# A change to a kernel

A Trainium2 kernel in raw Bass. Each change is traced through the code before it is run; then its result is given, and at the end why.

## The inputs

The reference program's inputs, by name, type and shape:

~~~text
x: float32 [128, 64, 128]
ctx_1024: float32 [128, 64, 128]
mask_BxS2_bf1: bool [128, 64]
L0_attn_W_qkv: float32 [3072, 128]
L0_attn_b_qkv: float32 [3072]
L0_attn_W_o: float32 [128, 1024]
L0_attn_b_o: float32 [128]
L0_xattn_Wq: float32 [128, 128]
L0_xattn_bq: float32 [128]
L0_xattn_Wk: float32 [128, 128]
L0_xattn_bk: float32 [128]
L0_xattn_Wv: float32 [128, 128]
L0_xattn_bv: float32 [128]
L0_xattn_Wo: float32 [128, 128]
L0_xattn_bo: float32 [128]
L0_ffn_weight: float32 [128, 128]
L0_ffn_ln_gamma: float32 [128]
L0_ffn_ln_beta: float32 [128]
L1_attn_W_basis: float32 [64, 128]
L1_attn_W_v: float32 [128, 128]
L1_attn_b_v: float32 [128]
L1_attn_W_o: float32 [128, 128]
L1_attn_b_o: float32 [128]
L1_xattn_ln_x_g: float32 [128]
L1_xattn_ln_x_b: float32 [128]
L1_xattn_ln_l_g: float32 [128]
L1_xattn_ln_l_b: float32 [128]
L1_xattn_qn_g: float32 [64]
L1_xattn_kn_g: float32 [64]
L1_xattn_Wq: float32 [128, 1024]
L1_xattn_Wkv: float32 [128, 2048]
L1_xattn_Wout: float32 [1024, 128]
L1_xattn_bout: float32 [128]
L1_ffn_Wg: float32 [8, 128]
L1_ffn_We: float32 [8, 128, 128]
L1_ffn_be: float32 [8, 128]
~~~

## The kernel

This version passes the check below. Parts that the changes do not touch are left out, as marked.

~~~python
from contextlib import ExitStack
import numpy as np
import concourse.bass as bass
from concourse import mybir
F32, F16, U32, U8 = mybir.dt.float32, mybir.dt.float16, mybir.dt.uint32, mybir.dt.uint8
ALU = mybir.AluOpType
ACT = mybir.ActivationFunctionType
AX = mybir.AxisListType
P = 128
B, S, D = 128, 64, 128
NH, DH = 16, 64
NP = NH // 2
INNER = NH * DH
TILES = 4
G = B * S // (TILES * P)
GT = TILES * P
# ... lines 17 to 19 left out
R = 64
# ... lines 21 to 39 left out
    at, out = 0, {}
# ... lines 41 to 49 left out
    def __init__(self, sem, per, lead=0):
        self.sem, self.per, self.lead = sem, per, lead
    def at(self, g, n):
        return g * self.per + (n + self.lead)
class Chain:
    def __init__(self, eng, sem):
        self.eng, self.sem, self.n = eng, sem, 0
# ... lines 57 to 63 left out
def decoder(nc, x, ctx_t, ctx, mask_t, weights_a, weights_b, weights_ab, be, consts, consts16, out):
# ... lines 65 to 68 left out
    with ExitStack() as stack:
# ... lines 70 to 75 left out
        pa = ps("pa", [P, 1024])
        pb = ps("pb", [P, 1024])
        pc = ps("pc", [P, 1024])
        pd = ps("pd", [P, 512])
        pe_ = ps("pe", [P, 512])
# ... lines 81 to 86 left out
        def w(name, a=0, b=None):
            c, buffer = ((ACOL, wts) if name in ACOL else (BCOL, wts) if name in BCOL else (ABCOL, wts_ab))
            c = c[name]
            return buffer[:, c.start + a:c.start + b if b is not None else c.stop]
# ... lines 91 to 93 left out
        ident = k("ident")
        state = sb("state", [P, G * GT])
        fstat = sb("fstat", [P, G * 2 * TILES])
        qblk = sb("qblk", [P, NP, 2, GT])
        kt = sb("kt", [P, NP, GT])
        v = sb("v", [P, 2, INNER])
        st = sb("st", [P, 2, 1024])
        zt = sb("zt", [P, NP, GT])
        pblk = sb("pblk", [P, NH, 2, S])
# ... lines 103 to 106 left out
        res = sb("res", [P, TILES, D])
# ... lines 108 to 120 left out
        def tiny(*shape):
            n = int(np.prod(shape))
            a = small[:, used[0]:used[0] + n]
            used[0] += n
            names = "abc"[:len(shape)]
            if len(shape) > 1:
                a = a.rearrange(f"p ({' '.join(names)}) -> p {' '.join(names)}", **dict(zip(names[1:], shape[1:])))
            return a
        ssq, lnv, rms = tiny(TILES), tiny(TILES), tiny(TILES)
        mx, sm, rs = tiny(2, NH), tiny(2, NH), tiny(2, NH)
        stats, mv = tiny(TILES, 6), tiny(TILES, 2)
        statsx, mvx = tiny(TILES, 6), tiny(TILES, 2)
        lnx, rstdx = tiny(TILES), tiny(TILES)
# ... lines 134 to 140 stand in the diff
        mqs = tiny(4)
        rz = tiny(NP, 2)
        rk = tiny(4, NH)
        rkl = tiny(4, NH)
        gqk = tiny(1)
        ffs = tiny(8)
        lg = tiny(TILES, E8)
        top = tiny(TILES, E8)
        topi = tiny(TILES, E8)
        selc = tiny(TILES, E8)
        selc2 = tiny(TILES, E8)
        cw = tiny(TILES, E8)
        p1, p2 = tiny(TILES), tiny(TILES)
        ix = tiny(TILES, 2)
# ... lines 155 to 161 left out
        latt, cwt, tl = kq[0:R, 0:GT], kq[0:E8, GT:2 * GT], kq[:, 2 * GT:3 * GT]
        x4 = kq[:, 3 * GT:4 * GT].rearrange("p (t c) -> p t c", c=D)
        cn = kq[:, 4 * GT:5 * GT].rearrange("p (t c) -> p t c", c=D)
        v1, z1 = kq[:, 5 * GT:6 * GT], kq[:, 6 * GT:7 * GT]
        s1, p1t = stx[:, 0:GT], stx[:, GT:2 * GT]
        x3, x5, x6 = x1, x_in, zx
        ztf = zt[:, :, :].rearrange("p a n -> p (a n)")
# ... lines 169 to 175 stand in the diff
        sqk = [pflat[:, 512 * i:512 * i + 512] for i in range(2)]
        def flat(a):
            return a[:, :, :].rearrange("p t c -> p (t c)")
        def hview(a, n=S):
            return a.rearrange("p (h n) -> p h n", n=n)
        def over(a, n):
            return a.unsqueeze(2).broadcast_to([a.shape[0], a.shape[1], n])
# ... lines 183 to 211 left out
        x3_stat, x3_rstd, x3_ready, x3_turned, x3t_ready, x3b_ready = (
            sig("x3_stat"), sig("x3_rstd"), sig("x3_ready"), sig("x3_turned"), sig("x3t_ready"), sig("x3b_ready"))
        lat_made, lat_kept, v1_made, v1_kept = sig("lat_made"), sig("lat_kept"), sig("v1_made"), sig("v1_kept")
# ... lines 215 to 220 left out
        yq_made, yq_squared, yq_sum, yq_root, yq_scaled, yq_turned, yq_a, yq_v = (
            sig("yq_made", TILES), sig("yq_squared", TILES), sig("yq_sum", TILES), sig("yq_root", TILES),
            sig("yq_scaled", TILES), sig("yq_turned", TILES), sig("yq_a", TILES), sig("yq_v", TILES))
# ... lines 224 to 227 left out
        yv_made, yv_kept, ys_made, ys_scaled, yp_ready, yl_made, yl_inv, yz_made, yz_kept, yo_made = (
# ... lines 229 to 273 left out
        def _(pe):
# ... lines 275 to 280 left out
            def pass_a(a, x):
                def context():
                    pe.wait_ge(c_loaded.sem, c_loaded.at(x, 16))
                    ctxt = flat(c_in)
                    pe.matmul(pc[:, 512:1024], w("xk"), ctxt, start=True, stop=True).then_inc(kx_made.sem, 1)
# ... lines 286 to 297 left out
                def queries_x():
                    pe.wait_ge(x1t_ready.sem, x1t_ready.at(x, 1))
                    pe.matmul(pe_[:, :], w("xq"), tx[:, :], start=True, stop=True).then_inc(qx_made.sem, 1)
# ... lines 301 to 436 left out
            def pass_b(m, n):
                def turn_xn():
                    pe.wait_ge(xn_ready.sem, xn_ready.at(n, 1))
                    if m is not None:
                        pe.wait_ge(cn_kept.sem, cn_kept.at(n, 0))
                    turn(pe_, nrm, xn_turned)
                def quantised():
                    pe.wait_ge(xq_ready.sem, xq_ready.at(n, 1))
                    pe.wait_ge(between.sem, 1)
                    for t in range(TILES):
                        last = pe.matmul(pe_[:, t * P:(t + 1) * P], tT[:, t * P:(t + 1) * P], wq[:, :],
                                         start=True, stop=True)
                    last.then_inc(f_made.sem, 1)
                def turn_x3():
                    pe.wait_ge(x3_ready.sem, x3_ready.at(n, 1))
                    turn(pe_, x3, x3_turned)
                def latents_1():
                    pe.wait_ge(x3t_ready.sem, x3t_ready.at(n, 1))
                    pe.matmul(pe_[0:R, :], w("basis"), tT[:, :], start=True, stop=True).then_inc(lat_made.sem, 1)
                def values_1():
                    pe.wait_ge(lat_kept.sem, lat_kept.at(n, 1))
                    for t in range(TILES):
                        last = pe.matmul(pe_[:, t * P:(t + 1) * P], tT[:, t * P:(t + 1) * P], w("v1"),
                                         start=True, stop=True)
                    last.then_inc(v1_made.sem, 1)
                def scores_1():
                    pe.wait_ge(v1_kept.sem, v1_kept.at(n, 1))
                    pe.matmul(pe_[:, :], ident16, causal_1, start=True, stop=False, skip_group_check=True)
                    for t in range(TILES):
                        a = slice(t * P, (t + 1) * P)
                        last = pe.matmul(pe_[:, a], latt[:, a], latt[:, a], start=False, stop=(t == TILES - 1),
                                         skip_group_check=True)
                    last.then_inc(s1_made.sem, 1)
                def turn_p1():
                    pe.wait_ge(p1_ready.sem, p1_ready.at(n, 1))
                    for t in range(TILES):
                        last = pe.transpose(pe_[:, t * P:(t + 1) * P], s1[:, t * P:(t + 1) * P], ident)
                    last.then_inc(p1_turned.sem, 1)
                def attend_1():
                    pe.wait_ge(p1t_ready.sem, p1t_ready.at(n, 1))
                    for t in range(TILES):
                        last = pe.matmul(pe_[:, t * P:(t + 1) * P], v1[:, t * P:(t + 1) * P],
                                         p1t[:, t * P:(t + 1) * P], start=True, stop=True)
                    last.then_inc(z1_made.sem, 1)
                def project_1():
                    pe.wait_ge(z1_kept.sem, z1_kept.at(n, 1))
                    for t in range(TILES):
                        last = pe.matmul(pe_[:, t * P:(t + 1) * P], z1[:, t * P:(t + 1) * P], w("o1"),
                                         start=True, stop=True)
                    last.then_inc(o1_made.sem, 1)
                def turn_ln():
                    pe.wait_ge(ln_ready.sem, ln_ready.at(n, 1))
                    turn(pe_, nrm, ln_turned)
                def turn_cn():
                    pe.wait_ge(cn_ready.sem, cn_ready.at(n, 1))
                    pe.wait_ge(ln_kept.sem, ln_kept.at(n, 1))
                    turn(pe_, cn, cn_turned)
                def queries(t):
                    dst = (pa, pc)[t % 2]
                    if t == 0:
# ... lines 497 to 530 stand in the diff
                    pe.matmul(pd[row:row + 32, :], k("sel", 32 * (u % 2), 32 * (u % 2) + 32), sqk[u % 2],
                              start=(u % 2 == 0), stop=(u % 2 == 1), skip_group_check=True).then_inc(yk_summed.sem, 1)
                def turn_sums(c):
                    pe.wait_ge(yk_sum_kept.sem, yk_sum_kept.at(m, c + 1))
                    for i in range(4):
# ... lines 536 to 542 stand in the diff
                                         w("yv", 512 * h, 512 * h + 512), start=True, stop=True)
                    last.then_inc(yv_made.sem, 1)
# ... lines 545 to 551 stand in the diff
                        last = pe.matmul(pc[:, P * p:P * p + P], kt[:, p, at:at + P],
                                         qblk[:, p, :, S * b:S * b + S], start=True, stop=True)
                    last.then_inc(ys_made.sem, 1)
                def attend_y(b):
                    pe.wait_ge(yp_ready.sem, yp_ready.at(m, b + 1))
                    pr = hview(st[:, b % 2, :])
                    if b % 4 == 0:
                        pe.wait_ge(yk_mean.sem, yk_mean.at(m, b // 4 + 1))
                    if b >= 1:
                        pe.wait_ge(yl_inv.sem, yl_inv.at(m, b))
                    for e in range(2):
                        last = pe.matmul(pd[S * e:S * e + S, :], k("ones", 0, S), pr[:, e:NH:2, :],
# ... lines 564 to 566 left out
                    if b >= 1:
                        pe.wait_ge(yz_kept.sem, yz_kept.at(m, b))
                    for p in range(NP):
                        last = pe.matmul(pb[:, P * p:P * p + P], v[:, b % 2, P * p:P * p + P],
                                         st[:, b % 2, P * p:P * p + P], start=True, stop=True)
                    last.then_inc(yz_made.sem, 1)
                def project_y(t):
                    if t == 0:
                        pe.wait_ge(yv_kept.sem, yv_kept.at(m, SEQ))
                    pe.wait_ge(yz_kept.sem, yz_kept.at(m, 2 * t + 2))
                    for p in range(NP):
                        last = pe.matmul(pa[:, t * P:t * P + P], zt[:, p, t * P:t * P + P],
# ... lines 579 to 581 left out
                def gate():
# ... lines 583 to 585 left out
                    for t in range(TILES):
                        last = pe.matmul(pc[:, E8 * t:E8 * t + E8], tx[:, t * P:(t + 1) * P], w("gate"),
                                         start=True, stop=True)
                    last.then_inc(gate_made.sem, 1)
                def experts(t):
                    dst = (pa, pb)[t % 2]
# ... lines 592 to 597 left out
                def expert_bias():
                    pe.wait_ge(cw_ready.sem, cw_ready.at(m, 1))
                    for t in range(TILES):
                        last = pe.transpose(pc[0:E8, 512 + t * P:512 + (t + 1) * P], cw[:, t, :], ident)
                    last.then_inc(cw_turned.sem, 1)
                    pe.wait_ge(cwt_ready.sem, cwt_ready.at(m, 1))
                    for t in range(TILES):
# ... lines 605 to 638 stand in the diff
                            if i == 0:
                                scores_1()
                            if i == 2:
                                turn_p1()
                            if i == 3:
# ... lines 644 to 666 left out
        def _(act):
# ... lines 668 to 670 left out
            def pass_a(a, x):
                own = Chain(act, act_own)
                def rms_root():
                    act.wait_ge(x_loaded.sem, x_loaded.at(a, 16))
                    act.wait_ge(n_turned.sem, n_turned.at(a, 0))
                    for t in range(TILES):
                        last = act.activation(nrm[:, t, :], x_in[:, t, :], ACT.Square, accum_out=ssq[:, t:t + 1])
                    own(last)
                    own(act.activation(lnv, ssq, ACT.Ln, scale=1.0 / D, bias=k("eps0")))
                    act.activation(rms, lnv, ACT.Exp, scale=-0.5).then_inc(rms_ready.sem, 1)
                def keep_q(p):
                    act.wait_ge(q_made.sem, q_made.at(a, p + 1))
                    for e in range(2):
                        r = slice(DH * e, DH * e + DH)
                        last = act.activation(qblk[r, p, e, :], pa[r, 512 * (p % 2):512 * (p % 2) + 512],
                                              ACT.Identity, bias=w("bq0", p, p + 1)[r])
                    last.then_inc(q_kept.sem, 1)
                def exps(t):
                    act.wait_ge(s_shifted.sem, s_shifted.at(a, t + 1))
                    act.activation(st[:, t % 2, :], st[:, t % 2, :], ACT.Exp).then_inc(s_exp.sem, 1)
# ... lines 691 to 698 left out
                def keep_z(t):
                    act.wait_ge(z_made.sem, z_made.at(a, t + 1))
                    act.activation(zta[t % 2].rearrange("p a n -> p (a n)"), pa[:, :],
                                   ACT.Copy).then_inc(z_kept.sem, 1)
                def keep_x1t():
                    act.wait_ge(x1_turned.sem, x1_turned.at(x, 1))
                    act.activation(tx[:, :], pe_[:, :], ACT.Copy).then_inc(x1t_ready.sem, 1)
# ... lines 706 to 711 left out
                def exps_x(t):
                    act.wait_ge(sx_shifted.sem, sx_shifted.at(x, t + 1))
                    act.activation(stx[:, :], stx[:, :], ACT.Exp).then_inc(sx_exp.sem, 1)
                def keep_px(t):
                    act.wait_ge(px_turned.sem, px_turned.at(x, t + 1))
                    act.activation(pt[t % 2][:, 0:4, :].rearrange("p a n -> p (a n)"), pb[:, 0:512],
                                   ACT.Copy).then_inc(px_a.sem, 1)
                def keep_zxt():
                    act.wait_ge(zx_turned.sem, zx_turned.at(x, 1))
                    act.activation(tx[:, :], pe_[:, :], ACT.Copy).then_inc(zxt_ready.sem, 1)
                def root(n, before, eps, log, means, dst, signal):
                    act.wait_ge(before.sem, before.at(n, 1))
                    own(act.activation(log, means[:, :, 1], ACT.Ln, bias=k(eps)))
                    act.activation(dst, log, ACT.Exp, scale=-0.5).then_inc(signal.sem, 1)
# ... lines 726 to 735 left out
                if a is not None:
                    for p in range(5, NP):
                        keep_q(p)
# ... lines 739 to 755 left out
                if x is not None:
                    root(x, r2_ready, "eps5", lnx, mvx, rstdx, rstd2)
                    root(x, stat3, "eps3", lnx, mvx, rstdf, rstd3)
# ... lines 759 to 765 left out
            def pass_b(m, n):
                own = Chain(act, act_own)
                def root(i, before, log, means, dst, signal):
                    act.wait_ge(before.sem, before.at(i, 1))
                    own(act.activation(log, means[:, :, 1], ACT.Ln, bias=k("eps5")))
                    act.activation(dst, log, ACT.Exp, scale=-0.5).then_inc(signal.sem, 1)
                def root_n(before, signal):
                    root(n, before, lnx, mvx, rstdx, signal)
                def keep(dst, src, before, signal, **affine):
                    act.wait_ge(before.sem, before.at(n, 1))
                    act.activation(dst, src, ACT.Identity if affine else ACT.Copy, **affine).then_inc(signal.sem, 1)
                def exp_1():
                    act.wait_ge(s1_shifted.sem, s1_shifted.at(n, 1))
                    act.activation(s1, s1, ACT.Exp, scale=R ** -0.5).then_inc(s1_exp.sem, 1)
                def keep_ln():
                    if m is not None:
                        act.wait_ge(yq_made.sem, yq_made.at(m, TILES))
                    keep(tl, pe_[:, :], ln_turned, ln_kept, scale=w("gl"), bias=w("bl"))
                def keep_cn():
# ... lines 785 to 803 stand in the diff
                    act.activation(st[:, 0, 0:512], pd[:, :], ACT.Copy).then_inc(yk_sum_kept.sem, 1)
                def key_root(c):
                    act.wait_ge(yk_mean.sem, yk_mean.at(m, c + 1))
                    own(act.activation(rkl, rk, ACT.Ln))
                    act.activation(rk, rkl, ACT.Exp, scale=-0.5).then_inc(yk_root.sem, 1)
                def keep_v(b):
                    act.wait_ge(yv_made.sem, yv_made.at(m, b + 1))
                    if b >= 2:
                        act.wait_ge(yz_made.sem, yz_made.at(m, b - 1))
                    act.activation(v[:, b % 2, :], pa[:, :], ACT.Copy).then_inc(yv_kept.sem, 1)
                def exps(b):
                    if b == 0:
                        act.wait_ge(x4b_ready.sem, x4b_ready.at(m, 1))
                    act.wait_ge(ys_scaled.sem, ys_scaled.at(m, b + 1))
                    act.activation(st[:, b % 2, :], st[:, b % 2, :], ACT.Exp,
                                   bias=mbl[:, b:b + 1]).then_inc(yp_ready.sem, 1)
                def inverse(b):
                    act.wait_ge(yl_made.sem, yl_made.at(m, b + 1))
                    if b >= 2:
# ... lines 823 to 857 stand in the diff
                                exp_1()
                            if i == 2:
                                keep(p1t, pe_[:, :], p1_turned, p1t_ready)
                            if i == 3:
                                keep(z1, pe_[:, :], z1_made, z1_kept, bias=w("bv1"))
# ... lines 863 to 866 left out
                        if n is not None and c == 1 and i == 1:
                            root_n(cn_stat, cn_rstd)
                        if n is not None and c == 0 and i == 4:
                            root_n(x4_stat, x4_rstd)
                if m is not None:
                    root(m, x5_stat, lnv, mv, rstd, x5_rstd)
                    act.wait_ge(gap_ready.sem, gap_ready.at(m, 1))
                    act.activation(p2, p2, ACT.Exp).then_inc(gap_exp.sem, 1)
                    act.wait_ge(cw_turned.sem, cw_turned.at(m, 1))
                    act.activation(cwt, pc[0:E8, 512:1024], ACT.Copy).then_inc(cwt_ready.sem, 1)
# ... lines 877 to 883 left out
        def _(pool):
            pool.memset(qblk[:, :, :, :], 0.0)
# ... lines 886 to 890 left out
            def pass_a(a, x):
                own = Chain(pool, pool_own)
                def residual():
                    pool.wait_ge(x_loaded.sem, x_loaded.at(a, 16))
                    pool.wait_ge(stat1.sem, stat1.at(a, 0))
                    pool.tensor_tensor(xb[:, :, :], x_in[:, :, :], tiled(w("ro0"), TILES),
                                       ALU.add).then_inc(xb_ready.sem, 1)
                def residual_x():
                    pool.wait_ge(x1_ready.sem, x1_ready.at(x, 1))
                    pool.wait_ge(r2_ready.sem, r2_ready.at(x, 0))
                    pool.tensor_tensor(xbx[:, :, :], x1[:, :, :], tiled(w("rxo"), TILES),
                                       ALU.add).then_inc(x1b_ready.sem, 1)
                def bias_vx():
                    pool.wait_ge(vx_masked.sem, vx_masked.at(x, 1))
                    pool.tensor_tensor(vdata, vdata, tiled(vbias, SEQ).rearrange("p b (i n) -> p b i n", n=16),
                                       ALU.add).then_inc(vx_ready.sem, 1)
# ... lines 907 to 911 left out
                def ffn_input():
# ... lines 913 to 918 left out
                    for t in range(TILES):
                        last = pool.tensor_scalar(y[:, t, :], x2[:, t, :], mvx[:, t, 0:1], rstdf[:, t:t + 1],
# ... lines 921 to 923 left out
                    pool.tensor_tensor(y[:, :, :], y[:, :, :], tiled(w("rfb"), TILES), ALU.add).then_inc(peak_done.sem, 1)
# ... lines 925 to 943 left out
            pool.partition_all_reduce(ffs[:, 2:3], ffs[:, 0:1], P, bass.bass_isa.ReduceOp.add).then_inc(peak_all.sem, 1)
            def pass_b(m, n):
                own = Chain(pool, pool_own)
                def residual_m():
# ... lines 948 to 952 left out
                    pool.tensor_tensor(xbx[:, :, :], x4, tiled(w("ryo"), TILES), ALU.add).then_inc(x4b_ready.sem, 1)
                def ffn_input():
                    if m is not None:
                        pool.wait_ge(x3_stat.sem, x3_stat.at(n, 0))
# ... lines 957 to 965 left out
                    pool.tensor_tensor(nrm[:, :, :], nrm[:, :, :], tiled(w("rfb"), TILES), ALU.add).then_inc(xn_ready.sem, 1)
                def residual_n():
                    pool.wait_ge(x3_ready.sem, x3_ready.at(n, 1))
                    if m is not None:
# ... lines 970 to 979 stand in the diff
                    pool.tensor_tensor(sqk[0], kt[:, p, :], kt[:, p, :], ALU.mult).then_inc(yk_squared_p.sem, 1)
                def place_latents():
                    pool.wait_ge(ln_kept.sem, ln_kept.at(n, 1))
                    if m is not None:
                        pool.wait_ge(yv_made.sem, yv_made.at(m, SEQ))
                    pool.sem_inc(pool_hold, 1)
                    pool.tensor_copy(kvt[:, :, S:2 * S], hview(tl)).then_inc(lat_placed.sem, 1)
                if n is not None:
# ... lines 988 to 999 stand in the diff
            pass_b(None, 0)
            with pool.Fori(0, G - 1) as g:
                pass_b(g, g + 1)
            pass_b(G - 1, None)
        @block.vector
        def _(dve):
# ... lines 1006 to 1012 left out
            dve.tensor_scalar(maskb[0:S, :], mask8[:, :], -1.0, 1e30, ALU.add, ALU.mult).then_inc(setup.sem, 1)
            def pass_a(a, x):
# ... lines 1015 to 1022 left out
                def norm_apply(n, dst, src, means, root, before, signal):
                    dve.wait_ge(before.sem, before.at(n, 1))
                    for t in range(TILES):
                        last = dve.tensor_scalar(dst[:, t, :], src[:, t, :], means[:, t, 0:1], root[:, t:t + 1],
                                                 ALU.subtract, ALU.mult)
                    last.then_inc(signal.sem, 1)
                def normalise():
                    dve.wait_ge(rms_ready.sem, rms_ready.at(a, 1))
                    dve.tensor_tensor(nrm[:, :, :], x_in[:, :, :], over(rms, D), ALU.mult).then_inc(n_ready.sem, 1)
# ... lines 1032 to 1034 left out
                def keep_k(p):
                    dve.wait_ge(k_made.sem, k_made.at(a, p + 1))
                    dve.tensor_scalar(kt[:, p, :], pc[:, 512 * (p % 2):512 * (p % 2) + 512], w("bk0", p, p + 1), None,
                                      ALU.add).then_inc(k_kept.sem, 1)
                def keep_v(t):
                    dve.wait_ge(v_made.sem, v_made.at(a, t + 1))
                    dve.tensor_tensor(v[:, t % 2, :], pa[:, :], w("rv0"), ALU.add).then_inc(v_kept.sem, 1)
                def shift(t):
                    dve.wait_ge(s_made.sem, s_made.at(a, t + 1))
                    own(dve.tensor_reduce(mx[:, t % 2, :], hview(pc[:, :]), AX.X, ALU.max))
                    if t >= 2:
                        dve.wait_ge(p_ready.sem, p_ready.at(a, t - 1))
                    dve.tensor_tensor(hview(st[:, t % 2, :]), hview(pc[:, :]), over(mx[:, t % 2, :], S),
                                      ALU.subtract).then_inc(s_shifted.sem, 1)
                def sums(t):
# ... lines 1050 to 1053 left out
                    dve.reciprocal(rs[:, t % 2, :], sm[:, t % 2, :]).then_inc(s_norm.sem, 1)
# ... lines 1055 to 1076 left out
                def keep_px(t):
                    dve.wait_ge(px_turned.sem, px_turned.at(x, t + 1))
                    dve.tensor_copy(pt[t % 2][:, 4:8, :].rearrange("p a n -> p (a n)"),
                                    pb[:, 512:1024]).then_inc(px_v.sem, 1)
# ... lines 1081 to 1170 left out
            link(dve.tensor_scalar(wq[:, :], wq[:, :], 12582912.0, None, ALU.add))
            link(dve.tensor_scalar(wq[:, :], wq[:, :], -12582912.0, None, ALU.add))
            dve.tensor_scalar(wq[:, :], wq[:, :], 1.0, -1.0, ALU.min, ALU.max).then_inc(between.sem, 1)
            dve.wait_ge(between.sem, 1)
            def pass_b(m, n):
# ... lines 1176 to 1183 left out
                def norm_apply(i, dst, src, means, root, before, signal):
                    dve.wait_ge(before.sem, before.at(i, 1))
                    for t in range(TILES):
                        last = dve.tensor_scalar(dst[:, t, :], src[:, t, :], means[:, t, 0:1], root[:, t:t + 1],
                                                 ALU.subtract, ALU.mult)
                    last.then_inc(signal.sem, 1)
                def quantise():
                    dve.wait_ge(xn_turned.sem, xn_turned.at(n, 1))
                    own(dve.tensor_scalar(tT[:, :], pe_[:, :], ffs[:, 4:5], QB - 1e-5, ALU.mult, ALU.min))
                    dve.tensor_scalar(tT[:, :], tT[:, :], -QB + 1e-5, None, ALU.max).then_inc(xq_ready.sem, 1)
                def sum_x3():
                    dve.wait_ge(f_made.sem, f_made.at(n, 1))
                    own(dve.scalar_tensor_tensor(flat(res), pe_[:, :], ffs[:, 6:7], flat(x2), ALU.mult, ALU.add))
                    norm_stats(res, statsx, mvx, x3_stat)
                def shift_1():
                    dve.wait_ge(s1_made.sem, s1_made.at(n, 1))
                    own(dve.tensor_reduce(smx, hview(pe_[:, :], P), AX.X, ALU.max))
                    dve.tensor_tensor(hview(s1, P), hview(pe_[:, :], P), over(smx, P),
                                      ALU.subtract).then_inc(s1_shifted.sem, 1)
                def softmax_1():
                    dve.wait_ge(s1_exp.sem, s1_exp.at(n, 1))
                    own(dve.tensor_reduce(smx, hview(s1, P), AX.X, ALU.add))
                    own(dve.reciprocal(smx, smx))
                    dve.tensor_tensor(hview(s1, P), hview(s1, P), over(smx, P), ALU.mult).then_inc(p1_ready.sem, 1)
                def sum_x4():
                    dve.wait_ge(o1_made.sem, o1_made.at(n, 1))
                    dve.wait_ge(x3b_ready.sem, x3b_ready.at(n, 1))
                    own(dve.tensor_tensor(flat(res), pe_[:, :], flat(xb), ALU.add))
                    norm_stats(res, statsx, mvx, x4_stat)
                def make_x4():
                    if m is not None:
                        dve.wait_ge(x4b_ready.sem, x4b_ready.at(m, 1))
                    norm_apply(n, x4, res, mvx, rstdx, x4_rstd, x4_ready)
                    dve.wait_ge(x4_ready.sem, x4_ready.at(n, 1))
# ... lines 1218 to 1237 stand in the diff
                    dve.tensor_tensor(sqk[1], kt[:, p, :], kt[:, p, :], ALU.mult).then_inc(yk_squared_v.sem, 1)
                def key_mean(c):
                    dve.wait_ge(yk_sum_turned.sem, yk_sum_turned.at(m, c + 1))
                    dve.tensor_scalar(rk.rearrange("p b (r n) -> p b r n", n=4),
                                      pd[:, :].rearrange("p (b r n) -> p b r n", b=4, n=32)[:, :, :, 0:4],
                                      1.0 / DH, 1e-16, ALU.mult, ALU.max).then_inc(yk_mean.sem, 1)
                    dve.wait_ge(yk_root.sem, yk_root.at(m, c + 1))
                def scale_s(b):
# ... lines 1246 to 1248 left out
                    dve.tensor_tensor(hview(st[:, b % 2, :]), hview(pc[:, :]), over(rk[:, b % 4, :], S),
                                      ALU.mult).then_inc(ys_scaled.sem, 1)
                def norm_z(b):
                    dve.wait_ge(yl_inv.sem, yl_inv.at(m, b + 1))
                    dve.wait_ge(yz_made.sem, yz_made.at(m, b + 1))
                    for e in range(2):
                        r = slice(DH * e, DH * e + DH)
                        last = dve.tensor_tensor(
                            zt[r, :, S * b:S * b + S],
                            pb[r, :].rearrange("p (a e n) -> p a e n", e=2, n=S)[:, :, e, :],
                            hview(sqk[b % 2][r]), ALU.mult)
                    last.then_inc(yz_kept.sem, 1)
                def mixture():
                    dve.wait_ge(gate_made.sem, gate_made.at(m, 1))
                    own(dve.tensor_copy(lg.rearrange("p t e -> p (t e)"), pc[:, 0:TILES * E8]))
# ... lines 1264 to 1271 left out
                    own(dve.tensor_tensor(selc, tiled(k("iota"), TILES), over(ix[:, :, 0], E8), ALU.is_equal))
                    own(dve.tensor_tensor(selc2, tiled(k("iota"), TILES), over(ix[:, :, 1], E8), ALU.is_equal))
                    dve.wait_ge(gap_exp.sem, gap_exp.at(m, 1))
                    own(dve.tensor_scalar(p1, p2, 1.0, None, ALU.add))
                    own(dve.reciprocal(p1, p1))
                    own(dve.tensor_tensor(ix[:, :, 1], p2, p1, ALU.mult))
                    own(dve.tensor_tensor(selc, selc, over(p1, E8), ALU.mult))
                    own(dve.tensor_tensor(selc2, selc2, over(ix[:, :, 1], E8), ALU.mult))
                    dve.tensor_tensor(cw, selc, selc2, ALU.add).then_inc(cw_ready.sem, 1)
                    dve.wait_ge(cw_ready.sem, cw_ready.at(m, 1))
                    for t in range(TILES):
                        dve.wait_ge(e_made.sem, e_made.at(m, t + 1))
                        dve.tensor_tensor(hview(st[:, t % 2, :], D), hview((pa, pb)[t % 2][:, :], D), over(cw[:, t, :], D),
                                          ALU.mult).then_inc(e_scaled.sem, 1)
# ... lines 1286 to 1308 stand in the diff
                            norm_apply(n, nrm, x4, mvx, rstdx, ln_rstd, ln_ready)
                    if m is not None:
                        key_mean(c)
                    for i in range(5):
# ... lines 1313 to 1322 left out
                        if n is not None and c == 1 and i == 1:
                            dve.wait_ge(cb_loaded.sem, cb_loaded.at(n, 16))
                            norm_stats(c_in, statsx, mvx, cn_stat)
                        if n is not None and c == 1 and i == 2:
                            norm_apply(n, cn, c_in, mvx, rstdx, cn_rstd, cn_ready)
                if m is not None:
                    dve.wait_ge(yo_made.sem, yo_made.at(m, 1))
                    dve.wait_ge(x4b_ready.sem, x4b_ready.at(m, 1))
                    own(dve.tensor_tensor(flat(resx), pa[:, 0:512], flat(xbx), ALU.add))
                    norm_stats(resx, stats, mv, x5_stat)
                    norm_apply(m, x5, resx, mv, rstd, x5_rstd, x5_ready)
# ... lines 1334 to 1337 left out
                    own(dve.tensor_tensor(flat(resx), pd[:, :], flat(x5), ALU.add))
                    own(dve.tensor_tensor(flat(resx), flat(resx), flat(y), ALU.add))
                    norm_stats(resx, stats, mv, x6_stat)
                    dve.wait_ge(stored.sem, stored.at(m, 0))
                    norm_apply(m, x6, resx, mv, rstd, x6_rstd, x6_ready)
# ... lines 1343 to 1350 left out
def constants():
# ... lines 1352 to 1354 left out
    for e in range(2):
        sel[DH * e:DH * e + DH, e] = 1.0
        sel[DH * e:DH * e + DH, 32 + 2 + e] = 1.0
# ... lines 1358 to 1421 left out
~~~

## The check

Each version is built for the chip and then run in the instruction-level simulator with its race detector on. The run must end, and the outputs must be finite and agree with the reference within bounds. A version can fail by a data race, a semaphore race, a deadlock, NaN or inf, wrong values, a read of memory that it has not written, or a refusal by the build. The simulator fills memory that was never written with NaN and refuses most reads of bytes that still belong to an earlier tile.

## Change 1, to the kernel above

~~~diff
--- before.py
+++ after.py
@@ -134,7 +134,7 @@
         mxx, smx = tiny(NH), tiny(TILES)
         rstd, rstdf = tiny(TILES), tiny(TILES)
         fstl = tiny(8)
-        rq = tiny(NH)
+        rq = tiny(2, NH)
         mbl = tiny(SEQ)
         peaks, peak = tiny(2), tiny(2)
         bxqm = tiny(4)
@@ -169,7 +169,6 @@
         zta = [ztf[:, 1024 * i:1024 * i + 1024].rearrange("p (a n) -> p a n", n=P) for i in range(2)]
         pt = [ztf[:, 2048 + 1024 * i:3072 + 1024 * i].rearrange("p (a n) -> p a n", n=P) for i in range(2)]
         pflat = pblk[:, :, :, :].rearrange("p h a n -> p (h a n)")
-        sqt, qs = pflat[:, 0:1024], pflat[:, 1024:2048]
         kvt = vblk[:, :, :, :].rearrange("p b i n -> p (b i n)")[:, 0:SEQ * P].rearrange("p (b n) -> p b n", n=P)
         vdata = vblk[:, :, :, 0:16]
         vbias = fold[:, 0:D]
@@ -497,34 +496,32 @@
                         pe.wait_ge(ln_kept.sem, ln_kept.at(m, 1))
                         pe.wait_ge(e_scaled.sem, e_scaled.at(m, 0))
                     if t >= 2:
-                        pe.wait_ge(yq_scaled.sem, yq_scaled.at(m, t - 1))
+                        pe.wait_ge(yq_a.sem, yq_a.at(m, t - 1))
+                        pe.wait_ge(yq_v.sem, yq_v.at(m, t - 1))
                     for c in range(2):
                         last = pe.matmul(dst[:, 512 * c:512 * c + 512], tl[:, t * P:(t + 1) * P],
                                          w("yq", 512 * c, 512 * c + 512), start=True, stop=True)
                     last.then_inc(yq_made.sem, 1)
                 def turn_q(t):
                     pe.wait_ge(yq_scaled.sem, yq_scaled.at(m, t + 1))
-                    if t >= 1:
-                        pe.wait_ge(yq_a.sem, yq_a.at(m, t))
-                        pe.wait_ge(yq_v.sem, yq_v.at(m, t))
                     for p in range(NP):
-                        last = pe.transpose(pb[:, P * p:P * p + P], qs[:, P * p:P * p + P], ident)
+                        last = pe.transpose((pa, pc)[t % 2][:, P * p:P * p + P], st[:, t % 2, P * p:P * p + P], ident)
                     last.then_inc(yq_turned.sem, 1)
                 def keys(c, p):
                     if p == 0 and c == 0:
-                        pe.wait_ge(yq_a.sem, yq_a.at(m, TILES))
-                        pe.wait_ge(yq_v.sem, yq_v.at(m, TILES))
                         pe.wait_ge(lat_placed.sem, lat_placed.at(m, 1))
                         pe.wait_ge(cn_kept.sem, cn_kept.at(m, 1))
                     if p == 0 and c == 1:
-                        pe.wait_ge(yz_kept.sem, yz_kept.at(m, 4))
+                        pe.wait_ge(ys_scaled.sem, ys_scaled.at(m, 4))
                     if p >= 2:
                         pe.wait_ge(yk_kept.sem, yk_kept.at(m, NP * c + p - 1))
-                    pe.matmul(pb[:, 512 * (p % 2):512 * (p % 2) + 512], w("yk", P * p, P * p + P),
+                    pe.matmul((pb, pc)[c][:, 512 * (p % 2):512 * (p % 2) + 512], w("yk", P * p, P * p + P),
                               kvt[:, 4 * c:4 * c + 4, :], start=True, stop=True).then_inc(yk_made.sem, 1)
                 def key_sums(c, u):
                     if c == 0 and u == 0:
                         pe.wait_ge(x6_stat.sem, x6_stat.at(m, 0))
+                    if c == 1 and u == 0:
+                        pe.wait_ge(yl_inv.sem, yl_inv.at(m, 4))
                     squared = (yk_squared_p, yk_squared_v)[u % 2]
                     pe.wait_ge(squared.sem, squared.at(m, NP // 2 * c + u // 2 + 1))
                     row = 32 * (u // 2)
@@ -536,7 +533,10 @@
                         last = pe.transpose(pd[:, P * i:P * i + P], st[:, 0, P * i:P * i + P], ident)
                     last.then_inc(yk_sum_turned.sem, 1)
                 def values_y(b):
-                    if b >= 1:
+                    if b == 0:
+                        pe.wait_ge(yq_a.sem, yq_a.at(m, TILES - 1))
+                        pe.wait_ge(yq_v.sem, yq_v.at(m, TILES - 1))
+                    else:
                         pe.wait_ge(yv_kept.sem, yv_kept.at(m, b))
                     for h in range(2):
                         last = pe.matmul(pa[:, 512 * h:512 * h + 512], kvt[:, b, :],
@@ -545,7 +545,10 @@
                 def scores_y(b):
                     if b % 4 == 0:
                         pe.wait_ge(yk_kept.sem, yk_kept.at(m, NP * (b // 4) + NP))
-                    if b >= 1:
+                    if b == 0:
+                        pe.wait_ge(yq_a.sem, yq_a.at(m, TILES))
+                        pe.wait_ge(yq_v.sem, yq_v.at(m, TILES))
+                    else:
                         pe.wait_ge(ys_scaled.sem, ys_scaled.at(m, b))
                     at = P * (b % 4)
                     for p in range(NP):
@@ -605,34 +608,47 @@
                         last = pe.matmul(pd[:, t * P:(t + 1) * P], cwt[:, t * P:(t + 1) * P], be_sb[:, :],
                                          start=True, stop=True)
                     last.then_inc(be_made.sem, 1)
-                for t in range(TILES + 1):
-                    if m is not None and t < TILES:
-                        queries(t)
-                    if m is not None and t >= 1:
-                        turn_q(t - 1)
-                    if n is not None and t == 1:
-                        turn_xn()
-                    if n is not None and t == 2:
-                        quantised()
+                if m is not None:
+                    queries(0)
+                    queries(1)
                 for c in range(2):
                     for p in range(NP + 2):
                         if m is not None and p < NP:
                             keys(c, p)
                         if m is not None and p >= 2:
                             key_sums(c, p - 2)
-                        if n is not None and c == 0 and p == 3:
-                            turn_x3()
-                        if n is not None and c == 0 and p == 6:
-                            latents_1()
-                    if n is not None:
-                        if c == 0:
-                            values_1()
-                        else:
+                        if m is not None and c == 0:
+                            if p == 1:
+                                turn_q(0)
+                            if p == 3:
+                                turn_q(1)
+                                queries(2)
+                            if p == 5:
+                                queries(3)
+                            if p == 6:
+                                turn_q(2)
+                            if p == 8:
+                                turn_q(3)
+                        if m is not None and p == 8:
+                            values_y(4 * c)
+                        if n is not None and c == 0:
+                            if p == 1:
+                                turn_xn()
+                            if p == 4:
+                                quantised()
+                            if p == 7:
+                                turn_x3()
+                            if p == 9:
+                                latents_1()
+                        if n is not None and c == 1 and p == 8:
                             turn_ln()
                     if m is not None:
                         turn_sums(c)
+                        scores_y(4 * c)
+                    if n is not None and c == 0:
+                        values_1()
                     for i in range(5):
-                        if m is not None and i < 4:
+                        if m is not None and 1 <= i < 4:
                             values_y(4 * c + i)
                             scores_y(4 * c + i)
                         if n is not None and c == 0:
@@ -785,19 +801,20 @@
                     if m is not None:
                         act.wait_ge(yv_made.sem, yv_made.at(m, SEQ))
                     keep(kvt[:, :, 0:S], hview(pe_[:, :]), cn_turned, cn_kept, scale=w("gx"), bias=w("bx"))
+                def query_square(t):
+                    act.wait_ge(yq_made.sem, yq_made.at(m, t + 1))
+                    act.activation(v[:, t % 2, :], (pa, pc)[t % 2][:, :], ACT.Square).then_inc(yq_squared.sem, 1)
                 def query_root(t):
-                    act.wait_ge(yq_made.sem, yq_made.at(m, t + 1))
-                    act.activation(sqt, (pa, pc)[t % 2][:, :], ACT.Square).then_inc(yq_squared.sem, 1)
                     act.wait_ge(yq_sum.sem, yq_sum.at(m, t + 1))
-                    own(act.activation(rq, mx[:, t % 2, :], ACT.Ln))
-                    act.activation(rq, rq, ACT.Exp, scale=-0.5).then_inc(yq_root.sem, 1)
+                    own(act.activation(rq[:, t % 2, :], mx[:, t % 2, :], ACT.Ln))
+                    act.activation(rq[:, t % 2, :], rq[:, t % 2, :], ACT.Exp, scale=-0.5).then_inc(yq_root.sem, 1)
                 def keep_q(t):
                     act.wait_ge(yq_turned.sem, yq_turned.at(m, t + 1))
-                    act.activation(qblk[0:DH, :, 0, t * P:(t + 1) * P], hview(pb[0:DH, :], P), ACT.Copy,
+                    act.activation(qblk[0:DH, :, 0, t * P:(t + 1) * P], hview((pa, pc)[t % 2][0:DH, :], P), ACT.Copy,
                                    scale=gqk[0:DH]).then_inc(yq_a.sem, 1)
                 def keep_k(c, p):
                     act.wait_ge(yk_made.sem, yk_made.at(m, NP * c + p + 1))
-                    act.activation(kt[:, p, :], pb[:, 512 * (p % 2):512 * (p % 2) + 512],
+                    act.activation(kt[:, p, :], (pb, pc)[c][:, 512 * (p % 2):512 * (p % 2) + 512],
                                    ACT.Copy).then_inc(yk_kept.sem, 1)
                 def keep_sums(c):
                     act.wait_ge(yk_summed.sem, yk_summed.at(m, NP * c + NP))
@@ -823,35 +840,54 @@
                         act.wait_ge(yz_kept.sem, yz_kept.at(m, b - 1))
                     own(act.activation(sqk[b % 2], pd[:, :], ACT.Ln))
                     act.activation(sqk[b % 2], sqk[b % 2], ACT.Exp, scale=-1.0).then_inc(yl_inv.sem, 1)
-                for t in range(TILES + 1):
-                    if m is not None and t < TILES:
-                        query_root(t)
-                    if m is not None and t >= 1:
-                        keep_q(t - 1)
-                    if n is not None and t == 2:
-                        root_n(x3_stat, x3_rstd)
+                if m is not None:
+                    query_square(0)
+                    query_square(1)
+                    query_root(0)
+                    query_root(1)
                 for c in range(2):
-                    for p in range(NP):
-                        if m is not None:
+                    for p in range(NP + 1):
+                        if m is not None and p < NP:
                             keep_k(c, p)
-                        if n is not None and c == 0 and p == 3:
+                        if m is not None and c == 0:
+                            if p == 1:
+                                keep_q(0)
+                            if p == 3:
+                                keep_q(1)
+                                query_square(2)
+                            if p == 4:
+                                query_root(2)
+                            if p == 5:
+                                query_square(3)
+                        if n is not None and c == 0 and p == 5:
+                            root_n(x3_stat, x3_rstd)
+                        if m is not None and c == 0:
+                            if p == 5:
+                                query_root(3)
+                            if p == 6:
+                                keep_q(2)
+                            if p == 8:
+                                keep_q(3)
+                        if n is not None and c == 0 and p == 7:
                             keep(tT[:, :], pe_[:, :], x3_turned, x3t_ready)
-                        if n is not None and c == 0 and p == 6:
-                            keep(latt, pe_[0:R, :], lat_made, lat_kept)
                         if n is not None and c == 1 and p == 3:
                             root_n(ln_stat, ln_rstd)
                     if m is not None:
-                        keep_sums(c)
+                        keep_v(4 * c)
                     if n is not None:
                         if c == 0:
-                            keep(v1, pe_[:, :], v1_made, v1_kept)
+                            keep(latt, pe_[0:R, :], lat_made, lat_kept)
                         else:
                             keep_ln()
                     if m is not None:
+                        keep_sums(c)
                         key_root(c)
+                    if n is not None and c == 0:
+                        keep(v1, pe_[:, :], v1_made, v1_kept)
                     for i in range(5):
+                        if m is not None and 1 <= i < 4:
+                            keep_v(4 * c + i)
                         if m is not None and i < 4:
-                            keep_v(4 * c + i)
                             exps(4 * c + i)
                         if n is not None and c == 0:
                             if i == 0:
@@ -970,10 +1006,8 @@
                         pool.wait_ge(x4_stat.sem, x4_stat.at(n, 0))
                     pool.tensor_tensor(xb[:, :, :], x3[:, :, :], tiled(w("ro1"), TILES), ALU.add).then_inc(x3b_ready.sem, 1)
                 def square(c, p):
-                    if p == 0 and c == 0:
-                        pool.wait_ge(yq_turned.sem, yq_turned.at(m, TILES))
                     if p == 0 and c == 1:
-                        pool.wait_ge(yz_kept.sem, yz_kept.at(m, 4))
+                        pool.wait_ge(yz_kept.sem, yz_kept.at(m, 3))
                     if p >= 2:
                         pool.wait_ge(yk_summed.sem, yk_summed.at(m, NP * c + p - 1))
                     pool.wait_ge(yk_kept.sem, yk_kept.at(m, NP * c + p + 1))
@@ -988,12 +1022,12 @@
                     ffn_input()
                 if m is not None:
                     residual_m()
-                if n is not None:
-                    residual_n()
-                if m is not None:
-                    for c in range(2):
+                for c in range(2):
+                    if m is not None:
                         for p in range(0, NP, 2):
                             square(c, p)
+                    if n is not None and c == 0:
+                        residual_n()
                 if n is not None:
                     place_latents()
                 own.done()
@@ -1218,20 +1252,20 @@
                     norm_stats(x4, statsx, mvx, ln_stat)
                 def query_sum(t):
                     dve.wait_ge(yq_squared.sem, yq_squared.at(m, t + 1))
-                    own(dve.tensor_reduce(sm[:, t % 2, :], hview(sqt), AX.X, ALU.add))
+                    own(dve.tensor_reduce(sm[:, t % 2, :], hview(v[:, t % 2, :]), AX.X, ALU.add))
                     dve.tensor_scalar(mx[:, t % 2, :], sm[:, t % 2, :], 1.0 / DH, 1e-16, ALU.mult,
                                       ALU.max).then_inc(yq_sum.sem, 1)
                 def keep_q(t):
                     dve.wait_ge(yq_turned.sem, yq_turned.at(m, t + 1))
-                    dve.tensor_scalar(qblk[DH:P, :, 1, t * P:(t + 1) * P], hview(pb[DH:P, :], P), gqk[DH:P],
+                    dve.tensor_scalar(qblk[DH:P, :, 1, t * P:(t + 1) * P], hview((pa, pc)[t % 2][DH:P, :], P), gqk[DH:P],
                                       None, ALU.mult).then_inc(yq_v.sem, 1)
                 def scale_q(t):
                     dve.wait_ge(yq_root.sem, yq_root.at(m, t + 1))
-                    dve.tensor_tensor(hview(qs), hview((pa, pc)[t % 2][:, :]), over(rq, DH),
+                    dve.tensor_tensor(hview(st[:, t % 2, :]), hview((pa, pc)[t % 2][:, :]), over(rq[:, t % 2, :], DH),
                                       ALU.mult).then_inc(yq_scaled.sem, 1)
                 def square(c, p):
-                    if p == 1 and c == 0:
-                        dve.wait_ge(yq_turned.sem, yq_turned.at(m, TILES))
+                    if p == 1 and c == 1:
+                        dve.wait_ge(yz_kept.sem, yz_kept.at(m, 4))
                     if p >= 2:
                         dve.wait_ge(yk_summed.sem, yk_summed.at(m, NP * c + p - 1))
                     dve.wait_ge(yk_kept.sem, yk_kept.at(m, NP * c + p + 1))
@@ -1286,23 +1320,35 @@
                         dve.wait_ge(e_scaled.sem, e_scaled.at(m, t + 1))
                         own(dve.tensor_reduce(y[:, t, :], st[:, t % 2, :].rearrange("p (e n) -> p n e", e=E8), AX.X,
                                               ALU.add))
-                for t in range(TILES + 1):
-                    if m is not None and t < TILES:
-                        query_sum(t)
-                    if m is not None and t >= 1:
-                        keep_q(t - 1)
-                    if m is not None and t < TILES:
-                        scale_q(t)
-                    if n is not None and t == 1:
-                        quantise()
-                    if n is not None and t == 2:
-                        sum_x3()
-                    if n is not None and t == 3:
-                        norm_apply(n, x3, res, mvx, rstdx, x3_rstd, x3_ready)
+                if m is not None:
+                    query_sum(0)
+                    query_sum(1)
+                    scale_q(0)
+                    scale_q(1)
                 for c in range(2):
                     for p in range(1, NP, 2):
+                        if m is not None and c == 0 and p == 5:
+                            scale_q(2)
                         if m is not None:
                             square(c, p)
+                        if n is not None and c == 0 and p == 1:
+                            quantise()
+                        if n is not None and c == 0 and p == 5:
+                            sum_x3()
+                        if m is not None and c == 0:
+                            if p == 1:
+                                keep_q(0)
+                            if p == 3:
+                                keep_q(1)
+                                query_sum(2)
+                            if p == 5:
+                                query_sum(3)
+                                keep_q(2)
+                                scale_q(3)
+                        if n is not None and c == 0 and p == 5:
+                            norm_apply(n, x3, res, mvx, rstdx, x3_rstd, x3_ready)
+                        if m is not None and c == 0 and p == 7:
+                            keep_q(3)
                         if n is not None and c == 1 and p == 1:
                             make_x4()
                         if n is not None and c == 1 and p == 5:
~~~

### Trace

1. Hunks in order.
- `rq` becomes `tiny(2, NH)`: 16 more columns of `small`.
- The aliases `sqt`, `qs` on `pflat` go.
- PE: `queries(t>=2)` waits `yq_a`/`yq_v`; `turn_q` reads `st[:, t % 2]` and writes (pa, pc)[t%2]; `keys` goes to (pb, pc)[c] with other waits; `key_sums` gains a `yl_inv` wait.
- PE: `values_y(0)`/`scores_y(0)` gain `yq_a`/`yq_v` waits, and the schedule is re-interleaved.
- ACT: the square goes to `v[:, t % 2, :]`, and `query_root` and `keep_k` follow.
- Pool: `square` waits change and `residual_n` moves after the c=0 squares.
- DVE: `query_sum`, `scale_q`, `keep_q` and `square` change, with a new schedule.

2. `sqt`/`qs`: every printed use (square, reduce, scale, transpose) is rewritten. `small`'s width is not printed; 16 columns are 64 bytes at 4 bytes each, and no total can be formed.

3. Does `v` hold live data when squares land? For t=0, `yq_made` comes from PE, after the previous pass's `attend_y` reads. The Trainium skill states that matmuls start and complete in program order, so those reads are over. For t=2, `v[:,0]` was read by DVE's reduce(0); ACT already waited `yq_sum` 1 in `query_root(0)`, and the reduce sits behind `own` before that increment. t=3 is the same through `query_root(1)`. `keep_v(0)` overwrites `v[:,0]` after `query_root(2)`; `keep_v(1)` after `query_root(3)`.

4. `st`: `scale_q(2)` rewrites `st[:,0]`, read by `turn_q(0)`; DVE has passed `keep_q(0)`, which waits `yq_turned` 1. `scale_q(3)` follows `keep_q(1)`. `keep_sums(0)` on ACT writes `st[:,0,0:512]` after `keep_q(2)` waited `yq_turned` 3. `scale_s(1)` into `st[:,1]` is behind DVE `keep_q(3)`, `yq_turned` 4. For t=0 the last users are `mixture`'s own DVE reduces. Those four hazards have their edges.

5. `rq`, `mx`: `query_sum(2)` rewrites `mx[:,0]` after `scale_q(0)` saw `yq_root` 1, so ACT's Ln has read it. `query_root(2)` rewrites `rq[:,0]` after ACT's `keep_q(0)` saw `yq_turned` 1, which follows `yq_scaled` 1, the last reader.

6. pa/pc for queries. `turn_q(0)` overwrites pa after `yq_scaled` 1; that implies DVE's read, and through `query_sum` ACT's Square. `queries(2)` on pa waits `yq_a` 1 and `yq_v` 1; `queries(3)` on pc waits 2 and 2. The concurrent `keep_q` readers touch partitions 0-63 and 64-127, different quadrants. `values_y(0)` on pa waits 3 and 3, so `keep_q(2)` is done; `scores_y(0)` on pc waits 4 and 4, which also covers the `qblk` read formerly guarded in `keys`.

7. Keys in pc for c=1. `keys(1,0)` waits `ys_scaled` 4: `scale_s(3)` has read pc. `scores_y(4)` overwrites pc after `yk_kept` 16. In c=0, keys use pb; `attend_y(0)` follows `scores_y(0)`, which waited `yk_kept` 8. Does `keep_k(1,0)` overwrite `kt` under `scores_y(3)`? It waits `yk_made` 9, and PE issues `keys(1,0)` after that score; the squares of c=0 are over by `yk_summed` 8.

8. pd and `sqk` with the `yz_kept` 4 wait gone from `keys`. `key_sums(1,0)` overwrites pd, last read by `inverse(3)`; `yl_inv` 4 covers it. Pool writes `sqk[0]`, last read by `norm_z(2)`: `yz_kept` 3 covers it. DVE writes `sqk[1]`, last read by `norm_z(3)`: its new wait of 4 covers it. At c=0 the removed `yq_turned` waits guarded the old aliases; the remaining reader, the previous pass's `norm_z`, is ordered through `project_y`'s `yz_kept` wait, then PE, then `yk_kept`. `inverse(4)` rewrites `sqk[0]` after ACT's `keep_sums(1)` saw `yk_summed` 16.

9. Can c=0 deadlock with m and n both present?
- PE p=1: `turn_q(0)` needs `yq_scaled` 1 (DVE prologue), then `turn_xn`.
- DVE p=1: `square(0,1)` needs `yk_kept` 2; `quantise` needs `turn_xn`; then `keep_q(0)`.
- PE p=3: `key_sums(1)` needs that square; `queries(2)` needs both `keep_q(0)`.
- ACT p=3 and 4: `query_square(2)`, then `query_root(2)` needs DVE `query_sum(2)`, which follows `keep_q(1)`.
- PE p=4: `keys` needs `yk_kept` 3; `quantised` needs `xq_ready`.
- DVE p=5: `scale_q(2)` needs `yq_root` 3; `square(0,5)` needs `yk_summed` 4 and `yk_kept` 6, both reachable from PE p=5; `sum_x3` needs `f_made`.

10. The tight knot is p=5. ACT runs `query_square(3)`, then `root_n(x3_stat)`, then `query_root(3)`; DVE runs `sum_x3`, `query_sum(3)`, `keep_q(2)`, `scale_q(3)`, `norm_apply`. `x3_stat` precedes `query_sum(3)` on DVE, matching ACT. `keep_q(2)` needs PE `turn_q(2)` at p=6, which needs `keys(0,6)` (`yk_kept` 5), `key_sums(4)` (Pool's `square(0,4)`) and `yq_scaled` 3. All precede the block. `scale_q(3)` needs `yq_root` 4, issued before ACT's `keep_k(0,6)`. `turn_x3` at p=7 needs `x3_ready`, next on DVE.

11. Tail of c=0: PE `turn_q(3)`, `values_y(0)`, `key_sums(7)`, `latents_1`; ACT `keep(tT)`, `keep_q(3)`, `keep_v(0)`, `keep(latt)`, `keep_sums(0)`. `latents_1` needs `x3t_ready`, earlier on ACT; `keep_sums` needs `yk_summed` 8 from PE p=9. `values_1` needs `lat_kept`, already issued. `keep(v1)` follows `key_root`, which needs DVE's `key_mean`. No cycle.

12. c=1: `turn_ln` now precedes `key_sums(1,7)`. It needs `ln_ready`, issued at DVE p=5, before `square(1,7)`; ACT's `root_n(ln_stat)` is at p=3. `keep_v(4)` needs `yv_made` 5 and `yz_made` 3, both earlier on PE. Pool's `residual_n` needs `x3_ready` and sits before `square(1,0)`; no c=0 square needs it, and its consumer `sum_x4` comes after the DVE c=0 key loop.

13. Boundary passes: with m None, the p=1, 4, 7, 9 actions on PE meet DVE p=1, 5 and ACT p=5, 7 in the same dependency order. With n None only the m parts remain, and no wait names `n`. Operands stay legal: GpSimd touches SBUF only, and `hview((pa, pc)...)` has the shape of the old pb view. Left-out lines 644-666 hold the `attend_y` calls and are not judged.

14. Forecast: no unordered reuse or cyclic wait appears in the printed lines. The riskiest new access is `keys(1, p)` on pc under scores, closed by `ys_scaled.at(m, 4)` and, on return, `yk_kept` 16. The residual risk is in unprinted lines. A pass is expected.

Verdict before the run: it passes the check (chance of passing: 84 in 100).

### Result

The version passed the check.

## Why change 1 passed

A near version deadlocked:

~~~text
DeadlockException: Deadlock detected!
simulate(): machine quiescent with 11 timeline(s) still parked — deadlock:
  Core 0: PE waits for PL, PL waits for DVE, DVE waits for PE.
  The program has branches, so an instruction said to be still to come may never run.
  Core 0: PE is stuck at I-1079 (Matmult, kernel.py:528): yk_squared_p (Sem206) is 0 and must be >= 1. PL I-2921 (TensorTensor, kernel.py:1014) would add 1, but comes 3 instructions after I-2914, where PL is stuck; 15 more instructions would add to it.
[cut]
~~~

From that version to this one:

~~~diff
--- before.py
+++ after.py
@@ -1023,10 +1023,10 @@
                 if m is not None:
                     residual_m()
-                if n is not None:
-                    residual_n()
-                if m is not None:
-                    for c in range(2):
+                for c in range(2):
+                    if m is not None:
                         for p in range(0, NP, 2):
                             square(c, p)
+                    if n is not None and c == 0:
+                        residual_n()
                 if n is not None:
                     place_latents()
~~~

The easiest break is Pool's place in the moved `x3` work. `residual_n` opens with `pool.wait_ge(x3_ready.sem, x3_ready.at(n, 1))`. After the change `x3_ready` is raised by the `norm_apply` that DVE issues at c=0, p=5, inside the key loop. Before reaching it DVE must pass `square(0,3)`, which waits for `yk_summed` 2, and PE produces that only through `key_sums(0, 0)` and `key_sums(0, 1)`. `key_sums(0, 0)` needs Pool's first square.

The near version called `residual_n()` ahead of all squares. The message shows PE stuck with `yk_squared_p` at 0, needing 1, and Pool stuck three instructions before I-2921, which would add it. Pool's wait is likely `x3_ready` and DVE's likely `yk_summed`, since the part of the message shown names neither.

Here `if n is not None and c == 0: residual_n()` follows Pool's four c=0 squares, so none of those squares waits behind `x3_ready`. Its result is used by `sum_x4`, after DVE's c=0 key loop.

In the kernel before the change the early place was safe: DVE issued that `norm_apply` at t == 3 of the query loop, before any square. The Trainium skill, on its page "PSUM — Partial Sum Buffer", states that the ScalarE, VectorE and GpSimdE queues are strict FIFO, so a wait on one of them blocks everything issued after it. The message shows the cycle.

On a chip. No chip run of this version is shown, and a pass in the simulator leaves that open.

The trace in hindsight. Step 12 decided it: `residual_n` "needs x3_ready", "no c=0 square needs it", and its consumer comes later. Steps 9 to 11 supply the rest, with DVE's squares waiting on PE's sums. The near version's cycle is the one these steps exclude, though the trace never says that `residual_n` in its former place would close it. Steps 3 and 12 lean on where `attend_y` is called, which is left out. The result settles the open doubt about those lines only for the simulator.

To carry over. When a producer is moved into a loop whose steps depend on another engine's queue, check whether a wait for that producer's signal on that other queue still sits ahead of the instructions the loop needs, and trace the cycle with the counts.
